# A change to a kernel

A Trainium2 kernel in raw Bass. Each change is traced through the code before it is run; then its result is given, and at the end why.

## The inputs

From the reference program:

~~~python
kernel_name = 'mk_decoder_preln_d1_seqx_r4_3bfc90'
~~~

The reference program's inputs, by name, type and shape:

~~~text
x: float32 [8, 256, 256]
ctx_1024: float32 [8, 256, 256]
L0_attn_in_proj_w: float32 [1160, 256]
L0_attn_conv_w: float32 [640, 4]
L0_attn_conv_b: float32 [640]
L0_attn_dt_bias: float32 [8]
L0_attn_A_log: float32 [8]
L0_attn_D: float32 [8]
L0_attn_ssm_norm_w: float32 [512]
L0_attn_out_proj_w: float32 [256, 512]
L0_attn_rms_w: float32 [256]
L0_attn_fc1_w: float32 [2048, 256]
L0_attn_fc2_w: float32 [256, 1024]
L0_xattn_igate_w: float32 [4, 768]
L0_xattn_igate_b: float32 [4]
L0_xattn_fgate_w: float32 [4, 768]
L0_xattn_fgate_b: float32 [4]
L0_xattn_out_w: float32 [256]
L0_ffn_w_gate: float32 [704, 256]
L0_ffn_w_up: float32 [704, 256]
L0_ffn_w_down: float32 [256, 704]
~~~

## The kernel

This version passes the check below. Parts that the changes do not touch are left out, as marked.

~~~python
from contextlib import ExitStack
import concourse.bass as bass
from concourse import mybir
F32 = mybir.dt.float32
I32 = mybir.dt.int32
BF16 = mybir.dt.bfloat16
ALU = mybir.AluOpType
ACT = mybir.ActivationFunctionType
AX = mybir.AxisListType
P = 128
B, S, D = 8, 256, 256
C = S // P
# ... lines 13 to 15 left out
NH, HD, NS = 8, 64, 64
CONV = 4
NCH = (DI + 2 * NS) // P
DIN = 2 * DI + 2 * NS + NH
# ... lines 20 to 46 left out
def middle(ap, n):
    return ap.unsqueeze(1).to_broadcast([ap.shape[0], n, ap.shape[1]])
# ... lines 49 to 108 left out
def build(nc, a, out):
    ctx = ExitStack()
    with ctx:
# ... lines 112 to 117 left out
        bank = [ps[:, k, :] for k in range(8)]
        m = Shared()
        m.nc, m.a, m.out, m.sb, m.plain, m.bank, m.ps = nc, a, out, sb, plain, bank, ps
# ... lines 121 to 131 left out
        m.head_c = sb("head_c", [P, 3, NH])
# ... lines 133 to 144 left out
        m.ident_h = sb("ident_h", [P, P], BF16)
        m.masked_h = sb("masked_h", [P, P], BF16)
# ... lines 147 to 149 left out
        def together(*parts):
            with ExitStack() as held, nc.Block() as m.block:
# ... lines 152 to 155 left out
        def allot_mamba(m):
            m.zs = sb("zs", [P, T, DI])
            m.xs = sb("xs", [P, T, DI])
            m.scores = sb("scores", [P, B, 3 * P])
            m.dt = sb("dt", [P, T, NH])
            m.da = sb("da", [P, T, NH])
            m.decay_to_end = sb("decay_to_end", [P, T, NH])
            m.decay_from_start = sb("decay_from_start", [P, T, NH])
# ... lines 164 to 170 left out
def softplus_finish(dve, done, exp_done, out, work, sign, before=2):
# ... lines 172 to 193 left out
class Quantiser:
    def __init__(self, dve, done, name, sb, width, lifted=None, lead=LEAD):
# ... lines 196 to 201 left out
        self.scale = sb(f"{name}_scale", [P, self.nb])
        self.inv = sb(f"{name}_inv", [P, self.nb])
    STEPS = 9
    STEPS_AWAY = 8
    def step(self, k, unit, x):
# ... lines 207 to 209 left out
        v, g, amax, scale, inv = self.v[:], self.g[:], self.amax[:], self.scale[:], self.inv[:]
        base = self.lead + (self.STEPS_AWAY if away else self.STEPS) * unit
        if away and k == 5:
            return
        if k > 0 and not (away and k == 6):
            dve.wait_ge(done, base + (k if k <= 5 or not away else k - 1))
        if k == 0:
            dve.tensor_reduce(amax, blocks(x), AX.X, ALU.max, apply_absolute_value=True).then_inc(done, 1)
        elif k == 1:
            dve.tensor_scalar(scale, amax, 1.0 / 6.0, 1e-12, ALU.mult, ALU.max).then_inc(done, 1)
        elif k == 2:
            dve.reciprocal(inv, scale).then_inc(done, 1)
# ... lines 222 to 233 left out
        else:
            dve.scalar_tensor_tensor(blocks(x), blocks(v), -1.0, inner(scale, QB), ALU.mult, ALU.mult).then_inc(done, 1)
def masks(pool, m, filled, selected):
# ... lines 237 to 240 left out
    pool.memset(m.ident_h[:], 0.0)
    pool.memset(m.masked_h[:], 0.0)
# ... lines 243 to 245 left out
    def diagonal(t):
        return pool.affine_select(out=t, in_=t, pattern=[[-1, P]], compare_op=ALU.not_equal, fill=1.0,
                                  base=0, channel_multiplier=1)
    def not_after(t, fill):
        return pool.affine_select(out=t, in_=t, pattern=[[1, P]], compare_op=ALU.is_ge, fill=fill,
                                  base=0, channel_multiplier=-1)
    diagonal(m.ident[:]).then_inc(selected, 1)
    diagonal(m.ident_h[:])
    not_after(m.le[:], 0.0)
    not_after(m.masked_h[:], MASKED)
    pool.affine_select(out=m.gt[:], in_=m.gt[:], pattern=[[-1, P]], compare_op=ALU.is_gt, fill=0.0,
                       base=0, channel_multiplier=1).then_inc(selected, 1)
# ... lines 258 to 260 left out
def on(stage, unit, *args, n=B):
    if 0 <= unit < n:
        stage(unit, *args)
def front(m):
    nc, sb, bank = m.nc, m.sb, m.bank
    SCAN, MLP = 9, 18
    STEPS = MLP + B + 3
    PAD = CONV - 1
    TAPPED = 6
    ORDER = [4, 0, 1, 2, 3]
    PAIRS = KM // 2
    flat = lambda t: t.rearrange("p t h -> p (t h)")
    heads = lambda ap: ap.rearrange("p (h c) -> p h c", h=NH)
    heads4 = lambda ap: ap.rearrange("p (h c) -> p h c", h=4)
    fold = sb("fold", [P, 4880])
    over_fold = carver(fold)
    conv = over_fold("conv", [P, 2, NCH, S])
    w_in = over_fold("w_in", [P, KD, DIN])
    e_own = sb("e_own", [P, NH * P])
    over_fold = carver(fold)
    e_conv = over_fold("e_conv", [P, NH * P])
    over_fold("conv_0_end", [P, NCH * S - NH * P])
    xn = over_fold("xn", [P, C, D])
    junk2 = over_fold("junk2", [P, D // 2]).bitcast(BF16)
    over_fold("conv_1_end", [P, NCH * S - C * D - D // 2])
    e_w_in = over_fold("e_w_in", [P, C, NH * P])
    E = [[e_conv, e_own[:]], [e_w_in[:, 0, :], e_w_in[:, 1, :]]]
    xpad_all = sb("xpad", [P, 2 * NCH * (PAD + S)])
    xpad = xpad_all[:].rearrange("p (r k t) -> p r k t", r=2, k=NCH)
    dtx = carver(xpad_all)("dtx", [P, 2, C, DI])
    xF_all = sb("xF", [P, 2 * 4 * S])
    xF = xF_all[:].rearrange("p (r k t) -> p r k t", r=2, k=4)
    over_xF = carver(xF_all)
    edtx = over_xF("edtx", [P, 2, DI])
    ygT = over_xF("ygT", [P, C, DI])
    bc = sb("bc", [P, C * DI])
    bF = bc[0:NS, 0:2 * S].rearrange("p (r t) -> p r t", r=2)
    cF = bc[0:NS, 2 * S:4 * S].rearrange("p (r t) -> p r t", r=2)
    dx = bc[:].rearrange("p (c e) -> p c e", c=C)
    st = sb("ln_st", [P, B, C, 6])
    mv = sb("ln_mv", [P, B, C, 2])
    ve = sb("ln_ve", [P, B, C])
    rstd = sb("ln_rstd", [P, B, C])
    neg_a = sb("neg_a", [P, NH])
    ms = sb("ms", [P, B, C])
    rs = sb("rs", [P, B, C])
    ms2 = sb("ms2", [P, B, C])
    rs2 = sb("rs2", [P, B, C])
    q_st = sb("q_st", [P, B, C, 6])
    q_mv = sb("q_mv", [P, B, C, 2])
    q_ve = sb("q_ve", [P, B, C])
    q_rstd = sb("q_rstd", [P, B, C])
    W = T * NH
    segs = sb("segs", [P, 2048])
    over_segs = carver(segs)
    work = [over_segs(f"sp{k}", [P, W]) for k in range(5)]
    raw = over_segs("dt_raw", [P, W])
    ones = over_segs("ones", [P, P])
    both = over_segs("cs", [P, 2, P])
    rest = over_segs("cs_rest", [P, 2, P])
    pieces = over_segs("cs_pieces", [P, 3 * P]).bitcast(BF16).rearrange("p (g k t) -> p g k t", g=2, k=3)
    rows_dram = nc.dram_tensor("segment_rows", (W, 6, P), BF16).ap()
    stationary = segs[:, 0:1024].bitcast(BF16).rearrange("p (r e) -> p r e", r=2)
    moving = segs[:, 1024:2048].bitcast(BF16).rearrange("p (r e) -> p r e", r=2)
    FLOOR, ON_GRID = -200.0, 1.5 * 2.0 ** 15
    ROWS_IN = 4 * 16
    over_z = carver(m.zs[:].rearrange("p t e -> p (t e)"))
    over_x = carver(m.xs[:].rearrange("p t e -> p (t e)"))
    w_fc2 = over_z("w_fc2", [P, KM, D])
    m.ffn_w = over_z("ffn_w", [P, FFN_W])
    gate = over_x("gate", [P, 2, 2 * S])
    hid = over_x("hid", [P, 2, KM, S])
    q = over_x("q", [P, C, D])
    kT = over_x("kT", [P, 2, KD, S])
    UNIT = FFN_W // B
    s = m.plain(
# ... lines 337 to 343 stand in the diff
    x_in = [m.plain(f"x_in{b}")[f"x_in{b}"] for b in range(B)]
    rows_in = [m.plain(f"rows_in{r}")[f"rows_in{r}"] for r in range(2)]
    g = m.plain(
        "wq_step x_u k_in0 k_in1 fc1_ps gate_ready hid_ready fc2_ps x1_ready q_stats q_mv_ready q_ve_ready "
        "q_rstd_ready q_ready qT_ps qT_ready gates_ps gates_saved ffn_w_in fc2_in")
    k_in = (g["k_in0"], g["k_in1"])
    wq = Quantiser(nc.vector, g["wq_step"], "wq", over_z, UNIT, lead=0)
    TAPS = [(m.conv_w, "conv_w"), (m.conv_b, "conv_b"), (m.head_c, "head_c")]
    LATER = [(m.norm_w, "norm_w"), (m.rms_w, "rms_w"), (m.w_out, "w_out"), (m.gate_w, "gate_w"),
             (m.gate_b, "gate_b"), (m.out_w, "out_w"), (m.w_fc1, "w_fc1")]
    block = m.block
    @block.sync
    def _(sp):
        src = m.a["x"].rearrange("(t p) d -> p t d", p=P)
        for b in range(B):
            here = slice(C * b, C * (b + 1))
            sp.dma_start(m.x_res[:, here, :], src[:, here, :]).then_inc(x_in[b], 16)
            if b == 1:
                for kk in range(KD):
                    sp.dma_start(w_in[:, kk, :], m.a["w_in"][:, kk, :]).then_inc(s["w_in_in"], 16)
        for dst, name in LATER:
            sp.dma_start(dst[:], m.a[name]).then_inc(s["later_in"], 16)
        for phase in COUNTS:
            raise_counts(sp, m, phase)
        sp.wait_ge(s["pieces_ready"], 1)
        sp.dma_start(rows_dram, pieces.rearrange("p g k t -> p (g k) t")).then_inc(s["seg_stored"], 16)
        sp.wait_ge(s["segs_set"], 1)
        for n in range(T):
            r = n % 2
            after(sp, s["seg_ps"], 2 * (n - 1))
            for half in range(2):
                src = rows_dram[n * NH:(n + 1) * NH, 3 * half:3 * half + 3, :].rearrange("h k t -> k h t")
                to = 6 * half
                sp.dma_start(moving[to:to + 3, r, :].rearrange("k (h t) -> k h t", h=NH), src)\
                  .then_inc(rows_in[r], 16)
                sp.dma_start(stationary[to + 3:to + 6, r, :].rearrange("k (h t) -> k h t", h=NH), src)\
                  .then_inc(rows_in[r], 16)
        sp.wait_ge(s["ygT_ps"], T)
        sp.wait_ge(s["ms_ready"], T)
        sp.dma_start(w_fc2, m.a["w_fc2"]).then_inc(g["fc2_in"], 16)
        sp.dma_start(m.ffn_w, m.a["ffn_w"]).then_inc(g["ffn_w_in"], 16)
        for b in range(B):
            after(sp, g["gates_ps"], b - 1)
            sp.dma_start(kT[:, b % 2, :, :], m.a["ctxT"][:, :, b * S:(b + 1) * S]).then_inc(k_in[b % 2], 16)
    @block.gpsimd
    def _(pool):
        pool.memset(ones, 1.0)
        masks(pool, m, s["filled"], s["selected"])
        def rstds(b):
            pool.wait_ge(s["ln_mv"], b + 1)
            pool.tensor_scalar(ve[:, b, :], mv[:, b, :, 1], LN_EPS, None, ALU.add).then_inc(s["ln_ve"], 1)
            pool.wait_ge(s["ln_ve"], b + 1)
            pool.tensor_tensor(rstd[:, b, :], ve[:, b, :], m.minus_half[:, 0:C], ALU.pow).then_inc(s["ln_rstd"], 1)
        def sum_weights():
# ... lines 398 to 403 stand in the diff
                pool.wait_ge(s["xs_saved"], n + 1)
                pool.wait_ge(s["g_ps"], B)
                after(pool, s["yg_ready"], n - 1)
                pool.tensor_tensor(heads(dx[:, c, :]), heads(m.xs[:, n, :]), inner(m.head_c[:, 2, :], HD), ALU.mult)\
                    .then_inc(s["dx_ready"], 1)
        def norm_gate(b):
            pool.wait_ge(s["ms_ready"], C * (b + 1))
            pool.tensor_scalar(ms[:, b, :], ms[:, b, :], 1.0 / DI, LN_EPS, ALU.mult, ALU.add).then_inc(s["ms_mean"], 1)
            pool.wait_ge(s["ms_mean"], b + 1)
            pool.tensor_tensor(rs[:, b, :], ms[:, b, :], m.minus_half[:, 0:C], ALU.pow).then_inc(s["rs_ready"], 1)
        def norm_sum(b):
            pool.wait_ge(s["ms2_ready"], C * (b + 1))
            pool.tensor_scalar(ms2[:, b, :], ms2[:, b, :], 1.0 / D, LN_EPS, ALU.mult, ALU.add)\
                .then_inc(s["ms2_mean"], 1)
            pool.wait_ge(s["ms2_mean"], b + 1)
            pool.tensor_tensor(rs2[:, b, :], ms2[:, b, :], m.minus_half[:, 0:C], ALU.pow).then_inc(s["rs2_ready"], 1)
        def q_rstds(b):
            pool.wait_ge(g["q_mv_ready"], b + 1)
            pool.tensor_scalar(q_ve[:, b, :], q_mv[:, b, :, 1], LN_EPS, None, ALU.add).then_inc(g["q_ve_ready"], 1)
            pool.wait_ge(g["q_ve_ready"], b + 1)
            pool.tensor_tensor(q_rstd[:, b, :], q_ve[:, b, :], m.minus_half[:, 0:C], ALU.pow)\
                .then_inc(g["q_rstd_ready"], 1)
        def add_mamba(b):
            pool.wait_ge(s["u2_ready"], b + 1)
            here = slice(C * b, C * (b + 1))
            pool.tensor_tensor(m.x_res[:, here, :], m.x_res[:, here, :], m.u_res[:, here, :], ALU.add)\
                .then_inc(g["x_u"], 1)
        for k in range(STEPS):
            on(rstds, 2 * k)
# ... lines 433 to 438 stand in the diff
            on(add_mamba, k - MLP)
            on(q_rstds, k - MLP - 1)
    @block.tensor
    def _(pe):
        def turn_u(b):
            pe.wait_ge(s["u_ready"], b + 1)
            after(pe, s["uT_ready"], b)
            for kk in range(KD):
                for c in range(C):
                    last = pe.transpose(bank[0][:, kk * S + c * P:kk * S + (c + 1) * P],
                                        m.u_res[:, C * b + c, kk * P:(kk + 1) * P], m.ident[:])
            last.then_inc(s["u_ps"], 1)
        def turned_u(b, kk):
            return m.xnT[:, b, kk * S:(kk + 1) * S]
        def time_steps(j):
            pe.wait_ge(s["w_in_in"], 16 * KD)
            pe.wait_ge(s["uT_ready"], 2 * j + 2)
            for n in range(4 * j, 4 * j + 4):
                for kk in range(KD):
                    last = pe.matmul(bank[7][:, n * NH:(n + 1) * NH],
                                     turned_u(n // C, kk)[:, (n % C) * P:(n % C + 1) * P],
                                     w_in[:, kk, DIN - NH:DIN], start=(kk == 0), stop=(kk == KD - 1))
            last.then_inc(s["dt_ps"], 1)
        def sum_steps():
            pe.wait_ge(s["da_ready"], 1)
            pe.wait_ge(s["selected"], 2)
            pe.matmul(bank[7][:, P:2 * P], m.gt[:], flat(m.da[:]), start=True, stop=True)
            pe.matmul(bank[7][:, 2 * P:3 * P], m.le[:], flat(m.da[:]), start=True, stop=True)
            pe.transpose(bank[7][:, 3 * P:4 * P], flat(m.da[:]), m.ident[:]).then_inc(s["da_ps"], 1)
        def channels(b, tiles):
            pe.wait_ge(s["w_in_in"], 16 * KD)
            pe.wait_ge(s["uT_ready"], b + 1)
            for k in tiles:
                n, ch = NCH * b + k, ORDER[k]
                after(pe, s["xpad_ready"], n - 1)
                w0 = DI + ch * P
                for kk in range(KD):
                    last = pe.matmul(bank[1 + n % 2][:, 0:S], w_in[:, kk, w0:w0 + P], turned_u(b, kk),
                                     start=(kk == 0), stop=(kk == KD - 1))
                last.then_inc(s["xbc_ps"], 1)
        def rows(b, c):
            after(pe, s["z_saved"], C * b + c - 1)
            for kk in range(KD):
                last = pe.matmul(bank[3 + c][:], turned_u(b, kk)[:, c * P:(c + 1) * P], w_in[:, kk, 0:DI],
                                 start=(kk == 0), stop=(kk == KD - 1))
            last.then_inc(s["z_ps"], 1)
        def score(b):
            pe.wait_ge(s["silu_ready"], NCH * b + 1)
            after(pe, s["g_saved"], b)
            p = b % 2
            pe.matmul(bank[6][:, 0:S], bF[:, p, 0:P], cF[:, p, :], start=True, stop=True)
            pe.matmul(bank[6][:, S:S + P], bF[:, p, P:S], cF[:, p, P:S], start=True,
                      stop=True).then_inc(s["g_ps"], 1)
        def turn_x(b, c):
            pe.wait_ge(s["silu_ready"], NCH * b + NCH)
            after(pe, s["xs_saved"], C * b + c)
            for k in range(DI // P):
                last = pe.transpose(bank[5][:, k * P:(k + 1) * P], xF[:, b % 2, k, c * P:(c + 1) * P], m.ident[:])
            last.then_inc(s["xsT_ps"], 1)
        def decays(b, c):
            n = C * b + c
            r = n % 2
            pe.wait_ge(rows_in[r], ROWS_IN * (n // 2 + 1))
            pe.wait_ge(s["xpad_ready"], NCH * B)
# ... lines 503 to 514 stand in the diff
            pe.wait_ge(s["m_ready"], n + 1)
            pe.wait_ge(s["dtx_ready"], b + 1)
            if c == 1:
                pe.wait_ge(s["z_saved"], T)
            after(pe, s["y_sum"], n - 1)
            for h in range(NH):
                last = pe.matmul(bank[2 + c][:, h * HD:(h + 1) * HD], E[p][c][:, h * P:(h + 1) * P],
                                 dtx[:, p, c, h * HD:(h + 1) * HD], start=True, stop=True)
            if c == 1:
                pe.wait_ge(s["edtx_ready"], b + 1)
                after(pe, s["off_ready"], b)
                last = pe.matmul(bank[4][:], m.scores[:, b, P:2 * P], edtx[:, p, :], start=True, stop=True)
            last.then_inc(s["y_ps"], 1)
        def turn(b, c):
            n = C * b + c
            pe.wait_ge(s["yg_ready"], n + 1)
            pe.wait_ge(s["xs_saved"], T)
            after(pe, s["ygT_ready"], n)
            for k in range(DI // P):
                last = pe.transpose(bank[5][:, k * P:(k + 1) * P], m.zs[:, n, k * P:(k + 1) * P], m.ident[:])
            last.then_inc(s["ygT_ps"], 1)
        def project_out(b, c):
            pe.wait_ge(s["weights_scaled"], 1)
            pe.wait_ge(s["g_saved"], B)
            pe.wait_ge(s["ygT_ready"], C * b + c + 1)
            after(pe, s["u2_ready"], b)
            for k in range(DI // P):
                last = pe.matmul(bank[6][:, c * D:(c + 1) * D], ygT[:, c, k * P:(k + 1) * P], m.w_out[:, k, :],
                                 start=(k == 0), stop=(k == DI // P - 1))
            last.then_inc(s["o_ps"], 1)
        def turn_xn(b):
            pe.wait_ge(s["xn_ready"], b + 1)
            pe.wait_ge(s["decays_kept"], 1)
            after(pe, s["xnT_ready"], b)
            for kk in range(KD):
                for c in range(C):
                    last = pe.transpose(bank[7][:, kk * S + c * P:kk * S + (c + 1) * P],
                                        xn[:, c, kk * P:(kk + 1) * P], m.ident[:])
            last.then_inc(s["xnT_ps"], 1)
        def fc1(b, pair):
            n, r = PAIRS * b + pair, pair % 2
            pe.wait_ge(s["xnT_ready"], b + 1)
            pe.wait_ge(s["later_in"], 16 * len(LATER))
            pe.wait_ge(s["seg_read"], 2 * T)
            pe.wait_ge(s["y_sum"], T - 1 + r)
            after(pe, g["hid_ready"], n - 1)
            for half, base in ((0, 0), (2, HM)):
                for i in range(2):
                    col = base + (2 * pair + i) * P
                    for kk in range(KD):
                        last = pe.matmul(bank[half + r][:, i * S:(i + 1) * S], m.w_fc1[:, kk, col:col + P],
                                         m.xnT[:, b, kk * S:(kk + 1) * S], start=(kk == 0), stop=(kk == KD - 1))
            last.then_inc(g["fc1_ps"], 1)
        def fc2(b):
            p = b % 2
            pe.wait_ge(g["fc2_in"], 16)
            pe.wait_ge(s["off_ready"], B)
            pe.wait_ge(s["ygT_ready"], T)
            pe.wait_ge(g["hid_ready"], PAIRS * (b + 1))
            after(pe, g["x1_ready"], C * b)
            for c in range(C):
                for k in range(KM):
                    last = pe.matmul(bank[4 + c][:, 0:D], hid[:, p, k, c * P:(c + 1) * P], w_fc2[:, k, :],
                                     start=(k == 0), stop=(k == KM - 1))
                last.then_inc(g["fc2_ps"], 1)
        def turn_q(b):
            pe.wait_ge(g["q_ready"], b + 1)
            pe.wait_ge(s["u2_ready"], B)
            after(pe, g["qT_ready"], b)
            for k in range(KD):
                for c in range(C):
                    last = pe.transpose(bank[6][:, k * S + c * P:k * S + (c + 1) * P], q[:, c, k * P:(k + 1) * P],
                                        m.ident[:])
            last.then_inc(g["qT_ps"], 1)
        def gates(b):
            p = b % 2
            pe.wait_ge(g["qT_ready"], b + 1)
# ... lines 592 to 631 left out
            on(fc1, k - MLP, 1)
            on(turn, b - 2, 0)
            on(decays, b, 0)
            on(mix, b - 1, 0)
            on(turn, b - 2, 1)
            on(project_out, b - 2, 0)
            on(decays, b, 1)
            on(mix, b - 1, 1)
            on(project_out, b - 2, 1)
            on(turn_xn, b - 5)
            on(fc1, k - MLP, 2)
            on(fc1, k - MLP, 3)
            on(fc2, k - MLP - 1)
            on(turn_q, k - MLP - 2)
            on(gates, k - MLP - 3)
    @block.scalar
    def _(act):
        for dst, name in TAPS:
            act.dma_start(dst[:], m.a[name]).then_inc(s["taps_in"], 16)
        act.wait_ge(s["taps_in"], 16 * len(TAPS))
        act.activation(neg_a[:], m.head_c[:, 1, :], ACT.Exp).then_inc(s["sp_exp"], 1)
        act.wait_ge(s["pads_clear"], 1)
        def turned(b):
            act.wait_ge(s["u_ps"], b + 1)
            act.activation(m.xnT[:, b, :], bank[0][:], ACT.Copy).then_inc(s["uT_ready"], 1)
        def step_exp():
            act.wait_ge(s["sp_dve"], 1)
            act.activation(work[1], work[0], ACT.Exp, scale=-1.0).then_inc(s["sp_act"], 1)
        def pad(b, k):
            n = NCH * b + k
            act.wait_ge(s["xbc_ps"], n + 1)
            after(act, s["conv_ready"], NCH * (b - 1))
            act.activation(xpad[:, b % 2, k, PAD:], bank[1 + n % 2][:, 0:S], ACT.Copy).then_inc(s["xpad_ready"], 1)
        def first_tap(b, k):
            n, ch = NCH * b + k, ORDER[k]
            act.wait_ge(s["xpad_ready"], n + 1)
            act.wait_ge(s["silu_ready"], NCH * (b - 1))
            act.activation(conv[:, b % 2, k, :], xpad[:, b % 2, k, 0:S], ACT.Copy, scale=m.conv_w[:, ch, 0:1])\
               .then_inc(s["tap_ready"], 1)
        def silu(b, k):
            p, ch = b % 2, ORDER[k]
            act.wait_ge(s["conv_ready"], NCH * b + k + 1)
            if k == 0:
                after(act, s["g_ps"], b - 1)
                act.activation(bF[:, p, :], conv[0:NS, p, k, :], ACT.Silu, bias=m.conv_b[0:NS, ch:ch + 1])
                act.activation(cF[:, p, :], conv[NS:P, p, k, :], ACT.Silu,
                               bias=m.conv_b[NS:P, ch:ch + 1]).then_inc(s["silu_ready"], 1)
            else:
                if k == 1:
                    after(act, s["xsT_ps"], C * (b - 1))
                act.activation(xF[:, p, ch, :], conv[:, p, k, :], ACT.Silu,
                               bias=m.conv_b[:, ch:ch + 1]).then_inc(s["silu_ready"], 1)
        def scale_weights():
            act.wait_ge(s["later_in"], 16 * len(LATER))
            for k in range(DI // P):
                last = act.activation(m.w_out[:, k, :], m.w_out[:, k, :], ACT.Copy, scale=m.norm_w[:, k:k + 1])
            last.then_inc(s["weights_scaled"], 1)
        def save_scores(b):
            act.wait_ge(s["g_ps"], b + 1)
            act.activation(m.scores[:, b, :], bank[6][:, 0:3 * P], ACT.Copy).then_inc(s["g_saved"], 1)
        def silu_z(b, c):
            act.wait_ge(s["z_ps"], C * b + c + 1)
            act.activation(m.zs[:, C * b + c, :], bank[3 + c][:], ACT.Silu).then_inc(s["z_saved"], 1)
        def save_x(b, c):
            act.wait_ge(s["xsT_ps"], C * b + c + 1)
            act.activation(m.xs[:, C * b + c, :], bank[5][:], ACT.Copy).then_inc(s["xs_saved"], 1)
        def ends():
            act.wait_ge(s["da_ps"], 1)
            act.wait_ge(s["pieces_ready"], 1)
            act.activation(flat(m.decay_to_end[:]), bank[7][:, P:2 * P], ACT.Exp)
            act.activation(flat(m.decay_from_start[:]), bank[7][:, 2 * P:3 * P], ACT.Exp)\
               .then_inc(s["decays_kept"], 1)
        def exps(b, c):
            n = C * b + c
            if b == 1:
                act.wait_ge(s["z_ps"], T)
# ... lines 708 to 715 stand in the diff
            act.wait_ge(s["xsT_ps"], T)
            after(act, s["o_ps"], n - 1)
            act.activation(ygT[:, c, :], m.zs[:, n, :], ACT.Square, accum_out=ms[:, b, c:c + 1])\
               .then_inc(s["ms_ready"], 1)
        def turned_y(b, c):
            n = C * b + c
            act.wait_ge(s["ygT_ps"], n + 1)
            act.wait_ge(s["ms_ready"], n + 1)
            act.activation(ygT[:, c, :], bank[5][:], ACT.Copy).then_inc(s["ygT_ready"], 1)
        def squares2(b):
            act.wait_ge(s["u2_ready"], b + 1)
            for c in range(C):
                n = C * b + c
                after(act, s["ms2_ready"], n)
                act.activation(junk2, m.u_res[:, n, :], ACT.Square,
                               accum_out=ms2[:, b, c:c + 1]).then_inc(s["ms2_ready"], 1)
        def normed(b):
            act.wait_ge(s["rs2_ready"], b + 1)
            after(act, s["xnT_ps"], b)
            for c in range(C):
                last = act.activation(xn[:, c, :], m.u_res[:, C * b + c, :], ACT.Copy, scale=rs2[:, b, c:c + 1])
            last.then_inc(s["xn_ready"], 1)
        def turned_xn(b):
            act.wait_ge(s["xnT_ps"], b + 1)
            for kk in range(KD):
                cols = slice(kk * S, (kk + 1) * S)
                last = act.activation(m.xnT[:, b, cols], bank[7][:, cols], ACT.Copy, scale=m.rms_w[:, kk:kk + 1])
            last.then_inc(s["xnT_ready"], 1)
        def silu_gate(b, pair):
            n, r = PAIRS * b + pair, pair % 2
            act.wait_ge(s["yg_ready"], T)
            act.wait_ge(g["fc1_ps"], n + 1)
            after(act, g["hid_ready"], n - 1)
            act.activation(gate[:, r, :], bank[2 + r][:], ACT.Silu).then_inc(g["gate_ready"], 1)
        def turned_q(b):
            act.wait_ge(g["qT_ps"], b + 1)
            act.activation(m.xnT[:, b, :], bank[6][:], ACT.Copy).then_inc(g["qT_ready"], 1)
        for k in range(STEPS):
            b = k - SCAN
            if k == 6:
                step_exp()
            on(turned_xn, b - 6)
            for i in range(3):
                on(pad, k - 2, i)
                on(first_tap, k - 2 if k - 2 >= TAPPED else B, i)
                on(silu, k - 3, i)
            on(turned, 2 * k - 2)
            on(silu_z, k - 3, 0)
            for i in range(3, NCH):
                on(pad, k - 2, i)
                on(first_tap, k - 2 if k - 2 >= TAPPED else B, i)
                on(silu, k - 3, i)
            on(save_scores, k - 3)
            on(turned, 2 * k - 1)
            on(save_x, k - 3, 0)
            if k == 4:
                scale_weights()
            on(silu_z, k - 3, 1)
            on(save_x, k - 3, 1)
            if b == 0:
                ends()
            on(silu_gate, k - MLP, 0)
            on(silu_gate, k - MLP, 1)
            on(squares, b - 2, 0)
            on(turned_y, b - 2, 0)
            on(exps, b, 0)
            on(squares, b - 2, 1)
            on(turned_y, b - 2, 1)
            on(exps, b, 1)
            on(squares2, b - 4)
            on(normed, b - 5)
            on(silu_gate, k - MLP, 2)
            on(silu_gate, k - MLP, 3)
            on(turned_q, k - MLP - 2)
    @block.vector
    def _(dve):
# ... lines 792 to 811 left out
            for tap in range(CONV):
                for k in tiles:
                    n, ch = NCH * b + k, ORDER[k]
                    if tap == 0 and b >= TAPPED:
                        dve.wait_ge(s["xpad_ready"], n + 1)
                        dve.wait_ge(s["tap_ready"], n + 1 - NCH * TAPPED)
                        continue
                    if tap == 0:
                        dve.wait_ge(s["xpad_ready"], n + 1)
                        dve.tensor_scalar(conv[:, p, k, :], xpad[:, p, k, 0:S], m.conv_w[:, ch, 0:1], None,
                                          ALU.mult).then_inc(s["conv_step"], 1)
                        continue
                    if b < TAPPED:
                        before = PAD * (NCH * b + tiles[0]) + len(tiles) * (tap - 1) + (k - tiles[0]) + 1
                    else:
                        before = (PAD * NCH * TAPPED + (PAD - 1) * (NCH * (b - TAPPED) + tiles[0])
                                  + len(tiles) * (tap - 2) + (k - tiles[0]) + 1)
                    if b < TAPPED or tap > 1:
                        dve.wait_ge(s["conv_step"], before)
                    dve.scalar_tensor_tensor(conv[:, p, k, :], xpad[:, p, k, tap:tap + S],
                                             m.conv_w[:, ch, tap:tap + 1], conv[:, p, k, :], ALU.mult, ALU.add)\
                       .then_inc(s["conv_step"] if tap < PAD else s["conv_ready"], 1)
        def soft_start():
            dve.wait_ge(s["dt_ps"], 4)
            dve.tensor_tensor(raw.rearrange("p (t h) -> p t h", h=NH),
                              bank[7][:, 0:W].rearrange("p (t h) -> p t h", h=NH),
                              middle(m.head_c[:, 0, :], T), ALU.add).then_inc(s["cs_step"], 1)
            dve.wait_ge(s["cs_step"], 1)
            softplus_start(dve, s["sp_dve"], raw, work, 1.0)
        def soft_rest():
            n = softplus_finish(dve, s["sp_dve"], s["sp_act"], flat(m.dt[:]), work, 1.0)
            dve.wait_ge(s["sp_exp"], 1)
            dve.tensor_scalar(neg_a[:], neg_a[:], -1.0, None, ALU.mult).then_inc(s["sp_dve"], 1)
            dve.wait_ge(s["sp_dve"], n + 1)
            dve.tensor_tensor(m.da[:], m.dt[:], middle(neg_a[:], T), ALU.mult).then_inc(s["da_ready"], 1)
        def pieces_of_sums():
            at = 1
            def step(ins):
                nonlocal at
                at += 1
                ins.then_inc(s["cs_step"], 1)
                dve.wait_ge(s["cs_step"], at)
            turned = bank[7][:, 3 * P:4 * P]
            shifted, grid, below = work[0], work[1], work[2]
            dve.wait_ge(s["da_ps"], 1)
            dve.wait_ge(s["filled"], 1)
            step(dve.tensor_scalar(shifted, turned, FLOOR, ON_GRID, ALU.max, ALU.add))
            step(dve.tensor_scalar(grid, shifted, ON_GRID, None, ALU.subtract))
            step(dve.scalar_tensor_tensor(below, turned, FLOOR, grid, ALU.max, ALU.subtract))
            dve.tensor_tensor_scan(both[:, 0, :], ones, grid, 0.0, ALU.mult, ALU.add)
            step(dve.tensor_tensor_scan(both[:, 1, :], ones, below, 0.0, ALU.mult, ALU.add))
            step(dve.tensor_copy(pieces[:, :, 0, :], both))
            step(dve.tensor_tensor(rest, both, pieces[:, :, 0, :], ALU.subtract))
            step(dve.tensor_copy(pieces[:, :, 1, :], rest))
            step(dve.tensor_tensor(rest, rest, pieces[:, :, 1, :], ALU.subtract))
            dve.tensor_copy(pieces[:, :, 2, :], rest).then_inc(s["pieces_ready"], 1)
        def set_segs():
            dve.wait_ge(s["seg_stored"], 16)
            dve.memset(stationary, 0.0)
            dve.memset(moving, -1.0).then_inc(s["segs_kept"], 1)
            dve.wait_ge(s["segs_kept"], 1)
            dve.memset(stationary[0:12, :, :], 1.0).then_inc(s["segs_set"], 1)
        def inputs(b):
            p = b % 2
            dve.wait_ge(s["xs_saved"], C * (b + 1))
            dve.wait_ge(s["xsT_ps"], C * (B - 1))
            dve.wait_ge(s["conv_ready"], NCH * B)
            after(dve, s["y_ps"], C * (b - 1))
            for c in range(C):
                last = dve.tensor_tensor(heads(dtx[:, p, c, :]), heads(m.xs[:, C * b + c, :]),
                                         inner(m.dt[:, C * b + c, :], HD), ALU.mult)
            last.then_inc(s["dtx_ready"], 1)
            dve.wait_ge(s["dtx_ready"], b + 1)
            dve.wait_ge(s["decays_kept"], 1)
            after(dve, s["yg_ready"], C * (b - 1))
            dve.tensor_tensor(heads(edtx[:, p, :]), heads(dtx[:, p, 0, :]),
# ... lines 888 to 898 stand in the diff
            dve.wait_ge(s["dx_ready"], n + 1)
            y = dx[:, c, :]
            if c == 1:
                carried = edtx[:, p, :]
                dve.tensor_tensor(heads(carried), heads(bank[4][:]), inner(m.decay_from_start[:, n, :], HD), ALU.mult)\
                   .then_inc(s["off_ready"], 1)
                dve.wait_ge(s["off_ready"], b + 1)
                dve.tensor_tensor(y, y, carried, ALU.add).then_inc(s["y_off"], 1)
                dve.wait_ge(s["y_off"], b + 1)
            dve.tensor_tensor(y, bank[2 + c][:], y, ALU.add).then_inc(s["y_sum"], 1)
            dve.wait_ge(s["y_sum"], n + 1)
            dve.wait_ge(s["z_saved"], n + 1)
            dve.tensor_tensor(m.zs[:, n, :], y, m.zs[:, n, :], ALU.mult).then_inc(s["yg_ready"], 1)
        def sums(b):
            dve.wait_ge(s["rs_ready"], b + 1)
            dve.wait_ge(s["o_ps"], C * (b + 1))
            for c in range(C):
                here = m.u_res[:, C * b + c, :]
                last = dve.scalar_tensor_tensor(here, bank[6][:, c * D:(c + 1) * D], rs[:, b, c:c + 1], here,
                                                ALU.mult, ALU.add)
            last.then_inc(s["u2_ready"], 1)
        def hidden(b, pair):
            p, n, r = b % 2, PAIRS * b + pair, pair % 2
            dve.wait_ge(g["gate_ready"], n + 1)
            if pair == 0:
                after(dve, g["fc2_ps"], C * (b - 1))
            dve.tensor_tensor(hid[:, p, 2 * pair:2 * pair + 2, :].rearrange("p k t -> p (k t)"), bank[r][:],
                              gate[:, r, :], ALU.mult).then_inc(g["hid_ready"], 1)
        def residual(b):
            dve.wait_ge(g["x_u"], b + 1)
            for c in range(C):
                n = C * b + c
                dve.wait_ge(g["fc2_ps"], n + 1)
                dve.tensor_tensor(m.x_res[:, n, :], m.x_res[:, n, :], bank[4 + c][:, 0:D], ALU.add)\
                   .then_inc(g["x1_ready"], 1)
            dve.wait_ge(g["x1_ready"], C * (b + 1))
            for c in range(C):
                last = dve.bn_stats(q_st[:, b, c, :], m.x_res[:, C * b + c, :])
            last.then_inc(g["q_stats"], 1)
            dve.wait_ge(g["q_stats"], b + 1)
            for c in range(C):
                last = dve.bn_aggr(q_mv[:, b, c, :], q_st[:, b, c, :])
            last.then_inc(g["q_mv_ready"], 1)
        def gate_rows(b):
            dve.wait_ge(g["gates_ps"], b + 1)
            dve.tensor_tensor(m.graw[:, C * b:C * (b + 1), :],
                              bank[7][:, 0:C * 2 * XH].rearrange("p (c g) -> p c g", c=C),
                              middle(m.gate_b[:], C), ALU.add).then_inc(g["gates_saved"], 1)
        def norm(b):
            dve.wait_ge(g["q_rstd_ready"], b + 1)
            after(dve, g["qT_ps"], b)
            for c in range(C):
                last = dve.tensor_scalar(q[:, c, :], m.x_res[:, C * b + c, :], q_mv[:, b, c, 0:1],
                                         q_rstd[:, b, c:c + 1], ALU.subtract, ALU.mult)
            last.then_inc(g["q_ready"], 1)
        def quantise(b, first, end):
            if first == 0:
                dve.wait_ge(g["ffn_w_in"], 16)
                after(dve, g["wq_step"], Quantiser.STEPS * b)
            for k in range(first, end):
                wq.step(k, b, m.ffn_w[:, b * UNIT:(b + 1) * UNIT])
        for k in range(STEPS):
            b = k - SCAN
            on(sums, b - 3)
            if k == 6:
                soft_start()
            on(apply, 2 * k - 2)
            on(apply, 2 * k - 1)
            on(convolve, k - 2, [0, 1])
            if k == 6:
                soft_rest()
            if k == 8:
                set_segs()
            on(convolve, k - 2, [2, 3])
            if k == 7:
                pieces_of_sums()
# ... lines 975 to 993 left out
def gates(m):
    nc, sb, bank = m.nc, m.sb, m.bank
# ... lines 996 to 1022 left out
    block = m.block
    @block.gpsimd
# ... lines 1025 to 1028 left out
    @block.vector
# ... lines 1030 to 1063 left out
    @block.scalar
    def _(act):
        act.wait_ge(s["gt_dve"], 2)
        act.activation(work[1][:], work[0][:], ACT.Exp, scale=-1.0).then_inc(s["gt_act"], 1)
# ... lines 1068 to 1074 left out
        act.activation(nm[:], nm[:], ACT.Exp, scale=-1.0).then_inc(s["gt_act"], 1)
# ... lines 1076 to 1079 left out
    @block.tensor
# ... lines 1081 to 1104 left out
def mixer_and_ffn(m):
    nc, sb, bank, ps = m.nc, m.sb, m.bank, m.ps
    rmax = sb("rmax", [P, 2, XH * S], BF16)
    over_x = carver(m.xs[:].rearrange("p t e -> p (t e)"))
    over_s = carver(m.scores[:].rearrange("p b e -> p (b e)"))
# ... lines 1110 to 1145 left out
    block = m.block
    @block.sync
# ... lines 1148 to 1181 left out
    @block.tensor
    def _(pe):
        def args(b, p):
# ... lines 1185 to 1189 left out
            for par in range(2):
                pe.matmul(bank[par][:].rearrange("p (k t) -> p k t", k=2), m.minus_one[:], r[:, par], start=True,
                          stop=False, skip_group_check=True)
                last = pe.matmul(bank[par][:].rearrange("p (k t) -> p k t", k=2)[:, :, 0:P], m.ident_h[:],
                                 middle(m.masked_h[:], 2), start=False, stop=True, skip_group_check=True)
            last.then_inc(s["arg0_ps"], 1)
            pe.wait_ge(s["w1_exp"], LEAD + b)
            for par in range(2):
                pe.matmul(bank[2][:, par * S:(par + 1) * S].rearrange("p (k t) -> p k t", k=2), m.minus_one[:],
                          r[:, par, :, P:S], start=(par == 0), stop=False, skip_group_check=True)
            pe.matmul(bank[2][:].rearrange("p (h t) -> p h t", h=XH), m.ident_h[:], middle(m.masked_h[:], XH),
                      start=False, stop=True, skip_group_check=True).then_inc(s["arg1_ps"], 1)
        def scores(b, p, c, par):
# ... lines 1203 to 1209 left out
        def scores0(b, p):
            pe.wait_ge(s["w_ready"], LEAD + C * (b - 1) + 1)
            scores(b, p, 0, 0)
            scores(b, p, 0, 1).then_inc(s["qk_ps"], 1)
        def scores1_even(b, p):
# ... lines 1215 to 1217 left out
            scores(b, p, 1, 0).then_inc(s["half_ps"], 1)
        def scores1_odd(b, p):
            pe.wait_ge(s["half_ps"], LEAD + b + 1)
            scores(b, p, 1, 1).then_inc(s["qk_ps"], 1)
# ... lines 1222 to 1270 left out
    @block.scalar
    def _(act):
        def exps(b, p):
            act.wait_ge(m.gates_done, 1)
            for c, (w, src_ps, done) in enumerate(((w0, s["arg0_ps"], s["w0_exp"]), (w1, s["arg1_ps"], s["w1_exp"]))):
# ... lines 1276 to 1279 left out
                for i in range(XH):
# ... lines 1281 to 1283 left out
                    last = act.activation(w[:, p, i, :], src, ACT.Exp,
# ... lines 1285 to 1306 left out
        def lift_h(t, p):
            act.wait_ge(f["hq_step"], LEAD + Quantiser.STEPS_AWAY * t + 5)
            act.activation(hq.g[:], hq.g[:], ACT.Relu, bias=m.grid_bias[:], scale=GRID).then_inc(f["h_lifted"], 1)
        def lift_x(t, p):
            act.wait_ge(f["xq_step"], LEAD + Quantiser.STEPS_AWAY * t + 5)
            act.activation(xq.g[:], xq.g[:], ACT.Relu, bias=m.grid_bias[:], scale=GRID).then_inc(f["x_lifted"], 1)
        def norm(t, p):
            act.wait_ge(f["f_shift_ready"], LEAD + t + 1)
            act.wait_ge(f["xT_ps"], LEAD + t - 1)
            act.activation(xf[:, p, :], row(m.x_res, t), ACT.Identity, bias=shift[:, p, :], scale=rstd[:, p, :])\
# ... lines 1317 to 1320 left out
    @block.vector
    def _(dve):
# ... lines 1323 to 1332 left out
        def normalise(b, p):
# ... lines 1334 to 1338 left out
            STEPS = 5
            base = LEAD + STEPS * b
            dve.tensor_scalar(d, sums[:, :, :, XD], -1.0, None, ALU.mult).then_inc(s["post"], 1)
            dve.wait_ge(s["post"], base + 1)
            dve.tensor_tensor(d, sums[:, :, :, XD], d, ALU.max).then_inc(s["post"], 1)
            dve.wait_ge(s["post"], base + 2)
            nm = m.nm_tok[:].rearrange("p (c r) -> p c r", c=C)[:, :, bass.ds(b * XH, XH)]
            dve.scalar_tensor_tensor(d, d, 1e-8, nm, ALU.add, ALU.max).then_inc(s["post"], 1)
            dve.wait_ge(s["post"], base + 3)
            dve.reciprocal(den[:, p, :], den[:, p, :]).then_inc(s["post"], 1)
            dve.wait_ge(s["post"], base + 4)
# ... lines 1350 to 1356 left out
            dve.wait_ge(s["post"], base + 5)
# ... lines 1358 to 1362 left out
        def scale(b, p):
# ... lines 1364 to 1398 left out
        last = [stage for k in range(6, 9) for stage in ((step_x(k), 1), (step_h(k), 3))]
        mixer = [(lambda b, p: weights(b, p, 0), 1), (lambda b, p: weights(b, p, 1), 1), (variance, 3),
                 (normalise, 2), (scale, 3)]
        forward = [(product, 3), *first, (tile_stats, 0), (output, 5), (tile_mean, 0), *last]
        pipelines(dve, B, mixer, T, forward, BEGIN, OVERLAP)
    @block.gpsimd
    def _(pool):
# ... lines 1406 to 1412 left out
        def residual(b, p):
            pool.wait_ge(s["hn_ready"], LEAD + b + 1)
            rows = h[:, p, :, :].rearrange("p (c h) e -> p c (h e)", c=C)
            pool.tensor_tensor(rows, rows, middle(m.out_w[:], C), ALU.mult).then_inc(s["hn_scaled"], 1)
# ... lines 1417 to 1479 left out
~~~

## The check

Each version is built for the chip and then run in the instruction-level simulator with its race detector on. The run must end, and the outputs must be finite and agree with the reference within bounds. A version can fail by a data race, a semaphore race, a deadlock, NaN or inf, wrong values, a read of memory that it has not written, or a refusal by the build. The simulator fills memory that was never written with NaN and refuses most reads of bytes that still belong to an earlier tile.

## Change 1, to the kernel above

~~~diff
--- before.py
+++ after.py
@@ -337,7 +337,7 @@
         "tap_ready filled selected pads_clear w_in_in taps_in later_in "
         "ln_stats ln_mv ln_ve ln_rstd u_ready u_ps uT_ready dt_ps sp_dve sp_act sp_exp da_ready da_ps cs_step "
         "pieces_ready segs_kept segs_set seg_stored decays_kept xbc_ps xpad_ready conv_step conv_ready silu_ready "
-        "xsT_ps xs_saved z_ps z_saved g_ps g_saved "
+        "xsT_ps xs_saved z_ps z_saved g_ps g_saved g_masked e_ready "
         "seg_ps seg_read m_ready dtx_ready edtx_ready y_ps dx_ready off_ready y_off y_sum yg_ready ms_ready ms_mean "
         "rs_ready ygT_ps ygT_ready o_ps u2_ready ms2_ready ms2_mean rs2_ready xn_ready xnT_ps xnT_ready "
         "weights_scaled weights_summed")
@@ -398,6 +398,13 @@
             pool.wait_ge(s["later_in"], 16 * len(LATER))
             pool.tensor_tensor(m.gate_kv[:], m.gate_w[:, KD:2 * KD, :], m.gate_w[:, 2 * KD:, :], ALU.add)\
                 .then_inc(s["weights_summed"], 1)
+        def mask_scores(b):
+            pool.wait_ge(s["g_saved"], b + 1)
+            for block in (0, 2):
+                tile = m.scores[:, b, block * P:(block + 1) * P]
+                last = pool.affine_select(out=tile, in_=tile, pattern=[[1, P]], compare_op=ALU.is_ge, fill=0.0,
+                                          base=0, channel_multiplier=-1)
+            last.then_inc(s["g_masked"], 1)
         def skips(b):
             for c in range(C):
                 n = C * b + c
@@ -433,6 +440,7 @@
             on(rstds, 2 * k + 1)
             if k == 4:
                 sum_weights()
+            on(mask_scores, k - 3)
             on(skips, k - SCAN - 1)
             on(norm_gate, k - SCAN - 2)
             on(norm_sum, k - SCAN - 4)
@@ -503,12 +511,10 @@
             pe.wait_ge(s["selected"], 2)
             for half in range(2):
                 after(pe, s["seg_read"], 2 * n + half - 1)
-                pe.matmul(heads4(bank[half]), m.ident_h[:], middle(m.masked_h[:], 4), start=True, stop=False,
-                          skip_group_check=True)
                 for h in range(4):
                     cols = slice((4 * half + h) * P, (4 * half + h + 1) * P)
                     last = pe.matmul(bank[half][:, h * P:(h + 1) * P], stationary[:, r, cols], moving[:, r, cols],
-                                     start=False, stop=(h == 3), skip_group_check=True)
+                                     start=True, stop=True)
                 last.then_inc(s["seg_ps"], 1)
         def mix(b, c):
             n, p = C * b + c, b % 2
@@ -708,8 +714,10 @@
             after(act, s["y_ps"], n - 3)
             for half in range(2):
                 act.wait_ge(s["seg_ps"], 2 * n + half + 1)
-                act.activation(E[b % 2][c][:, 512 * half:512 * (half + 1)], bank[half][:], ACT.Exp)\
+                act.activation(E[b % 2][c][:, 512 * half:512 * (half + 1)], bank[half][:], ACT.Relu, scale=-1.0)\
                    .then_inc(s["seg_read"], 1)
+            act.wait_ge(s["seg_read"], 2 * (n + 1))
+            act.activation(E[b % 2][c], E[b % 2][c], ACT.Exp, scale=-1.0).then_inc(s["e_ready"], 1)
         def squares(b, c):
             n = C * b + c
             act.wait_ge(s["yg_ready"], n + 1)
@@ -888,11 +896,11 @@
                               inner(m.decay_to_end[:, C * b, :], HD), ALU.mult).then_inc(s["edtx_ready"], 1)
         def weights(b, c):
             n = C * b + c
-            dve.wait_ge(s["seg_read"], 2 * (n + 1))
-            dve.wait_ge(s["g_saved"], b + 1)
-            mask = m.scores[:, b, 0:P] if c == 0 else m.scores[:, b, 2 * P:3 * P]
+            dve.wait_ge(s["e_ready"], n + 1)
+            dve.wait_ge(s["g_masked"], b + 1)
+            kept = m.scores[:, b, 0:P] if c == 0 else m.scores[:, b, 2 * P:3 * P]
             e = heads(E[b % 2][c])
-            dve.tensor_tensor(e, e, middle(mask, NH), ALU.mult).then_inc(s["m_ready"], 1)
+            dve.tensor_tensor(e, e, middle(kept, NH), ALU.mult).then_inc(s["m_ready"], 1)
         def outputs(b, c):
             n, p = C * b + c, b % 2
             dve.wait_ge(s["y_ps"], n + 1)
~~~

### Trace

1. Hunks, in order.
 a. Semaphores `g_masked` and `e_ready` are added to `s`.
 b. Pool gains `mask_scores(b)`: two `affine_select` calls in place on columns 0:128 and 256:384 of `m.scores[:, b, :]`, then `g_masked` +1.
 c. The Pool loop calls it at `k - 3`, after `sum_weights`, before `skips`.
 d. `decays` on the tensor engine loses the mask matmul. Four matmuls into bank 0 or 1 each become `start=True, stop=True`.
 e. `exps` on the scalar engine reads the bank with `Relu, scale=-1.0`, then waits on `seg_read` and runs `Exp, scale=-1.0` in place over `E[b % 2][c]`, `e_ready` +1.
 f. `weights` on the vector engine waits on `e_ready` and `g_masked` in place of `seg_read` and `g_saved`.

2. Is the arithmetic still the same? In `decays`, rows `to:to+3` of `moving` hold the running-sum pieces against stationary 1.0. Rows `to+3:to+6` of `stationary` hold them against -1.0, so the bank holds x[s,t] = cs_t - cs_s. The Relu gives max(-x, 0), and the Exp gives exp(-max(-x, 0)) = exp(min(x, 0)). For t >= s the steps of the sum are products of a softplus with `neg_a`, which is minus an exponential. So x <= 0 up to rounding and the value is exp(x). On the diagonal x = 0 gives 1.

3. What becomes of t < s? There x may be as large as about 127 * 200 = 25400 with `FLOOR` at -200. An unclamped exponential would give inf, and inf * 0 is NaN. The clamp gives exp(0) = 1, which is then multiplied by a score of 0. Very negative x gives exp(-25400) = 0. Every value is finite.

4. Does the score mask keep the right triangle? `score(b)` puts source positions on partitions. Columns 0:256 come from `bF[:, p, 0:P]` against all of `cF`, and columns 256:384 from the second halves. Blocks 0 and 2 are thus diagonal blocks, while block 1 is source chunk 0 against target chunk 1 and must stay full. `for block in (0, 2)` hits exactly the two. The select keeps t - s >= 0 and fills 0.0 otherwise, the same geometry as `not_after`, which built `masked_h`. `weights` reads 0:P for c = 0 and 2P:3P for c = 1, both masked. `mix` reads P:2P, which is not written by Pool.

5. Does the loop name `block` disturb the later `@block.tensor`? The assignment is inside the function `mask_scores`, so it is local there. The outer `block = m.block` stays intact.

6. Ordering of the score bytes. `save_scores(b)` writes all three blocks and increments `g_saved`; Pool waits for b + 1, writes, and increments `g_masked` on the second select. Can the first select still be running then? Per the Trainium skill's GPSIMD reference, an instruction completes only when all eight cores are done, and each core works through its own share in sequence; the first select is finished too. The two selects touch disjoint columns, so no core reads what another wrote. `weights` waits on `g_masked` for b + 1: for b = 0 it is 1, for b = 4 it is 5, for b = 7 it is 8. All increments come from Pool in order.

7. `mix` for c = 1 reads block 1 and formerly got its ordering with `save_scores` through `m_ready`, whose producer waited on `g_saved`. That wait has gone from `weights`. The chain is now `g_saved` to Pool, `g_masked` to the vector engine, `m_ready` to the tensor engine. It still covers the scalar engine's write.

8. PSUM in `decays`: four groups in one 2 KiB bank, each with a start. The skill's PSUM page says a start clears the bits of the whole bank, not the data. Each group here is a single matmul over its own 128 columns and closes before the next begins, so nothing later accumulates on a cleared sum. Data of h = 0 survives the start of h = 1. Removing the mask matmul leaves no accumulation without a start. Operands are still bf16 on 128 partitions and 4 * 128 = 512 fp32 columns fill the bank.

9. Bank reuse: `after(pe, s["seg_read"], 2 * n + half - 1)`. For n = 1, half 0 the value is 1: Relu of tile 0, half 0 has read bank 0. For n = 15, half 1 it is 30, the count after tile 14, half 1. The Relu is now the only bank reader and it carries `seg_read`, so the tensor engine may refill while the SBUF Exp runs. `fc1` waits for `seg_read` 32 before banks 0 and 1 are reused; it also concerns only the PSUM reads.

10. The in-place Exp. Tile n: Relu halves raise `seg_read` to 2n + 1 and 2n + 2, and the new wait is for 2(n + 1). At n = 0 it is 2, at n = 7 it is 16, at n = 15 it is 32. The producer is the same queue and already issued, so there is no hang, and the read-after-write is fenced. `E[b % 2][c]` is an AP in every case: `e_conv` was already sliced and passed to `heads`, `e_own[:]` and the two `e_w_in` slices are APs. Each is [128, 1024] fp32 in SBUF, legal for the scalar engine.

11. Does anyone reach E between Relu and Exp? `weights` waits for `e_ready` n + 1: 1, 8, 16 at n = 0, 7, 15. `mix` comes behind `m_ready`. Overwriting: tile n reuses the slot of n - 4, whose matmuls raised `y_ps` to n - 3, and `after(act, s["y_ps"], n - 3)` stands before the first Relu. The carved overlays with `conv` and `w_in` keep their gates, `xpad_ready` NCH * B on the tensor engine and `z_ps` T at b = 1. The Exp touches only bytes that the Relu already took.

12. Deadlock through Pool? `mask_scores(0)` runs at k = 3 and waits on `save_scores(0)` at scalar step 3. Before it, Pool has done `rstds` 0 to 7. No later normalisation work is held up. `mask_scores(7)` at k = 10 needs `save_scores(7)`, which precedes `exps(1, 0)` in scalar step 10. `exps(0, c)` at step 9 needs only `seg_ps`, with no `y_ps` count. If the vector engine wants tile 0 weights, it needs `g_masked` 1 only, given at Pool step 3. `skips(0)` follows at k = 10 and already waits for `g_ps` 8. The tensor and vector loop bodies are partly left out, so exact positions are unseen there; the new edges point back to work seven steps older.

13. Remaining points. `front` declares 63 plain names before this change counts out at 61 + 2, plus 8, 2 and 20, so 93 in all; other stages' names are left out and the total cannot be formed. Correction: the 63 already includes neither addition nor omission beyond the printed lines; the printed new list sums to 63. `masked_h` and `ident_h` stay used by the mixer. `heads4` merely becomes unused. Relu with a scale is the same activation form as Exp, and the default bias is what the other Exp calls in `front` use.

14. Weighing: no fault survives. The riskiest new access is Pool's in-place write of `m.scores` between the scalar engine's save and the vector engine's read. It is closed by `pool.wait_ge(s["g_saved"], b + 1)` and `dve.wait_ge(s["g_masked"], b + 1)`. The possible NaN above the diagonal is closed by the Relu clamp. The forecast is a pass, with small doubt over the unseen loop bodies.

Verdict before the run: it passes the check (chance of passing: 92 in 100).

### Result

The version passed the check. It also gave the right result on a Trainium2 chip.

## Why change 1 passed

A near version produced NaN or inf:

~~~text
NonfiniteError: dt.float32@ps_set:[[4096, 128], [1, 512]]_acted has 8128 nonfinite elements, 12.40234375%
~~~

From that version to this one:

~~~diff
--- before.py
+++ after.py
@@ -338,5 +338,5 @@
         "ln_stats ln_mv ln_ve ln_rstd u_ready u_ps uT_ready dt_ps sp_dve sp_act sp_exp da_ready da_ps cs_step "
         "pieces_ready segs_kept segs_set seg_stored decays_kept xbc_ps xpad_ready conv_step conv_ready silu_ready "
-        "xsT_ps xs_saved z_ps z_saved g_ps g_saved g_masked "
+        "xsT_ps xs_saved z_ps z_saved g_ps g_saved g_masked e_ready "
         "seg_ps seg_read m_ready dtx_ready edtx_ready y_ps dx_ready off_ready y_off y_sum yg_ready ms_ready ms_mean "
         "rs_ready ygT_ps ygT_ready o_ps u2_ready ms2_ready ms2_mean rs2_ready xn_ready xnT_ps xnT_ready "
@@ -715,6 +715,8 @@
             for half in range(2):
                 act.wait_ge(s["seg_ps"], 2 * n + half + 1)
-                act.activation(E[b % 2][c][:, 512 * half:512 * (half + 1)], bank[half][:], ACT.Exp)\
+                act.activation(E[b % 2][c][:, 512 * half:512 * (half + 1)], bank[half][:], ACT.Relu, scale=-1.0)\
                    .then_inc(s["seg_read"], 1)
+            act.wait_ge(s["seg_read"], 2 * (n + 1))
+            act.activation(E[b % 2][c], E[b % 2][c], ACT.Exp, scale=-1.0).then_inc(s["e_ready"], 1)
         def squares(b, c):
             n = C * b + c
@@ -895,9 +897,9 @@
         def weights(b, c):
             n = C * b + c
-            dve.wait_ge(s["seg_read"], 2 * (n + 1))
+            dve.wait_ge(s["e_ready"], n + 1)
             dve.wait_ge(s["g_masked"], b + 1)
             kept = m.scores[:, b, 0:P] if c == 0 else m.scores[:, b, 2 * P:3 * P]
             e = heads(E[b % 2][c])
-            dve.scalar_tensor_tensor(e, e, 1.0, middle(kept, NH), ALU.min, ALU.mult).then_inc(s["m_ready"], 1)
+            dve.tensor_tensor(e, e, middle(kept, NH), ALU.mult).then_inc(s["m_ready"], 1)
         def outputs(b, c):
             n, p = C * b + c, b % 2
~~~

With the PSUM mask matmul gone from `decays`, entries with t < s carry positive differences, and an exponential of these can overflow. The place most easily broken is therefore the scalar engine's write of E in `exps`. The line that keeps it right is `ACT.Relu, scale=-1.0`, followed by `ACT.Exp, scale=-1.0`. Together they give exp(min(x, 0)), so no value exceeds 1. `mask_scores` then zeroes the matching scores, so the 1s add nothing.

The near version applied `ACT.Exp` straight to `bank[half][:]` and clamped only afterwards, with `ALU.min` in `weights`. Its message reports 8128 nonfinite elements in an "_acted" result of shape 128 by 512, which is likely one bank's Exp. 8128 is 128 * 127 / 2, the strict triangle of one 128 by 128 block, and 12.4% of 65536. One head overflowing throughout its triangle is likely. The message shows that the checker refuses the nonfinite value where it is produced, before the later `min`. Whether the near version's `min` would rescue the result on a chip is not run.

The added in-place step is ordered by `act.wait_ge(s["seg_read"], 2 * (n + 1))` and `dve.wait_ge(s["e_ready"], n + 1)`, and the masking by `g_saved` and `g_masked`. These are facts of the code.

The trace in hindsight. The forecast was right. Steps 2 to 4 decided it: clamp before the exponential, then zero scores.

Step 12, "the new edges point back to work seven steps older", is false of the new edges taken together. `mask_scores(b)` at k = b + 3 waits on `save_scores(b)` of the same step, and `e_ready` comes from `exps(b, c)` at k = b + 9, only one step before `mix(b, c)` at k = b + 10, which needs the product that `weights` makes from it. Only the `g_masked` edge into `weights` could be seven steps old, and the place of `weights` in the vector loop is not printed.

Step 13, "the printed new list sums to 63", is false. The list held 63 names before the change, 61 + 2, which makes the 93 right for the code before the change. It now holds 65, and 65 + 8 + 2 + 20 = 95.

Step 12's account of the tensor and vector loops rested on left-out lines. The pass settles that doubt for the simulator, and the separate chip run gave the right result.

To carry over. When a mask moves from before an exponential to after it, check that the argument of every discarded entry is bounded before the exponential is taken. A clamp on its result came too late for this check.
